# A change to a kernel

A Trainium2 kernel in raw Bass. Each change is traced through the code before it is run; then its result is given, and at the end why.

## The inputs

The reference program's inputs, by name, type and shape:

~~~text
L0_attn_hidden_states: float32 [8, 512, 128]
L0_attn_Wq: float32 [128, 128]
L0_attn_bq: float32 [128]
L0_attn_Wk: float32 [128, 128]
L0_attn_bk: float32 [128]
L0_attn_Wv: float32 [128, 128]
L0_attn_bv: float32 [128]
L0_attn_Wo: float32 [384, 128]
L0_attn_bo: float32 [128]
L0_attn_Wg: float32 [128, 3]
L0_attn_bg: float32 [3]
L0_attn_Wc: float32 [512, 128]
L0_attn_bc: float32 [128]
L0_attn_Ws: float32 [128, 1]
L0_attn_bs: float32 [1]
L0_ffn_Wq: float32 [1024, 128]
L0_ffn_keys: float32 [8, 32, 2, 64]
L0_ffn_W_down: float32 [8192, 128]
L0_ffn_W_up: float32 [8192, 128]
~~~

## The kernel

This version passes the check below. Parts that the changes do not touch are left out, as marked.

~~~python
from contextlib import ExitStack
import concourse.bass as bass
from concourse import mybir
from concourse.alu_op_type import AluOpType as ALU
F32 = mybir.dt.float32
BF16 = mybir.dt.bfloat16
ACT = mybir.ActivationFunctionType
AX_X = mybir.AxisListType.X
P = 128
RATIO = 4
SELECT_K = 64
WINDOW = 32
STEP_W = WINDOW // 2
N_HEADS = 16
# ... lines 15 to 55 left out
def program(nc, x, wq, bq, wk, bk, wv, bv, wo, bo, wg, bg, wc, bc, ws, bs,
            ffn_wq, ffn_keys, ffn_down, ffn_up, out):
    B, L, D = x.shape
    assert D == P and L % P == 0 and B % 2 == 0
    TB = L // P
    TILES = B * TB
    BLOCKS = L // RATIO
# ... lines 63 to 65 left out
    CS = BLOCKS + SELECT_K
    LAST = 2
    SCALE = float((D // N_HEADS) ** -0.5)
    HK = HEADS * KEYS
    assert TB == 4 and BLOCKS == P and TB * WKEYS + CS <= 512 and 2 * HK <= 512
    ctx = ExitStack()
    with ctx:
        def sb(name, shape, dt=F32):
            return ctx.enter_context(nc.sbuf_tensor(name, shape, dt))
        def bank(name):
            return ctx.enter_context(nc.psum_tensor(name, [P, 512], F32))
        def sem(name):
            return ctx.enter_context(nc.semaphore(name))
        sim_bank = [bank(f"sim{i}") for i in range(2)]
        scratch = [bank(f"scratch{i}") for i in range(2)]
        s_bank = bank("s_bank")
        out_bank = s_bank
        c_bank = bank("c_bank")
        f_bank = bank("f_bank")
        t_bank = bank("t_bank")
        side_bank = [c_bank, f_bank]
        z_bank = s_bank
        e_bank = s_bank
        last_c, last_f = sim_bank
        ident = sb("ident", [P, P])
        ones_row = sb("ones_row", [1, TB * P])
        rank_row = sb("rank_row", [P, SELECT_K])
        neg_half = sb("neg_half", [P, TILES])
        win_mask = sb("win_mask", [P, TB, WKEYS], BF16)
        ident16 = sb("ident16", [P, P], BF16)
        wq_sb, wk_sb, wv_sb = (sb(n, [P, D]) for n in ("wq_sb", "wk_sb", "wv_sb"))
        wc_sb = sb("wc_sb", [P, RATIO, D])
        wo_sb = sb("wo_sb", [P, 3, D])
        bq_sb, bqs_sb, bk_sb, bv_sb, bc_sb = (sb(n, [P, 1]) for n in ("bq_sb", "bqs_sb", "bk_sb", "bv_sb", "bc_sb"))
        bz_sb = sb("bz_sb", [4 * B, 1])
        fwq_sb = sb("fwq_sb", [P, HEADS, D])
        keys_sb = sb("keys_sb", [P, 2, P])
        keysT = sb("keysT", [P, HEADS, 2, KEYS])
        sim_w = sb("sim_w", [P, VECS * KEYS])
        down_sb = sb("down_sb", [P, 2, D])
        wup_sb = sb("wup_sb", [P, 2, D])
        part_id = sb("part_id", [P, 2, P])
        expert_of = sb("expert_of", [P, 2, TWO])
        downT = sb("downT", [P, TWO])
        rank_sum = sb("rank_sum", [P, HALF_H, CANDS])
        rank_first = sb("rank_first", [P, HALF_H])
# ... lines 112 to 118 stand in the diff
        unit_col = sb("unit_col", [P, TWO + 1])
        ahead = sb("ahead", [P, TWO])
        count_q32 = sb("count_q32", [P, TWO])
        count_q = sb("count_q", [P, TWO], BF16)
        count_s = sb("count_s", [P, TWO], BF16)
        zw_sb = sb("zw_sb", [P, 4])
        zw_rows = sb("zw_rows", [P, B, 4, B])
        up_sb = sb("up_sb", [TWO, D])
        x_sb = sb("x_sb", [P, TILES, D])
        xn_all = sb("xn_all", [P, TILES, D])
# ... lines 129 to 132 left out
        geluT = sb("geluT", [TWO, TILES * P])
        z_sb = sb("z_sb", [4 * B, L])
        gexp = sb("gexp", [P, 3, TB, B])
        gsig = sb("gsig", [P, 3, TILES])
        gexp1 = sb("gexp1", [P, 3, TILES])
        gpair, gall, gsum, gnorm = (sb(n, [P, TILES]) for n in ("gpair", "gall", "gsum", "gnorm"))
        gates = sb("gates", [P, 3, TB, B])
# ... lines 140 to 148 stand in the diff
        qw = sb("qw", [P, L])
        kw, vw = (sb(n, [P, WTOK]) for n in ("kw", "vw"))
        xsel = sb("xsel", [SELECT_K, D])
        csT = sb("csT", [P, CS])
        qcs, kcs, vcs = (sb(n, [P, CS]) for n in ("qcs", "kcs", "vcs"))
        vww = sb("vww", [WKEYS + 1, TB, D])
        vwc = sb("vwc", [P, 2, D])
# ... lines 156 to 160 left out
        p_cs = sb("p_cs", [P, CS])
        pT_win = sb("pT_win", [WKEYS + 1, TB, P])
        pT_cs = sb("pT_cs", [P, 2, P])
        spare = sb("spare", [P, 2, TB, D])
        sum2, nmean2, sq2, var2, rstd2, nmr2 = (
            sb(n, [P, TB]) for n in ("sum2", "nmean2", "sq2", "var2", "rstd2", "nmr2"))
        s_norm = [sb(f"s_norm{i}", [P, TB, D]) for i in range(2)]
# ... lines 168 to 175 left out
        sideT = sb("sideT", [P, L], BF16)
        squareT = sb("squareT", [P, L], BF16)
# ... lines 178 to 186 left out
        last_y = sb("last_y", [P, TB, D])
        st2 = sb("st2", [P, TB, 6])
        mv2 = sb("mv2", [P, TB, 2])
        c_sb = sb("c_sb", [TWO, L])
        actT = sb("actT", [TWO, L])
        tanh_f = sb("tanh_f", [P, TB, D])
        tanh1_f = sb("tanh1_f", [P, TB, D])
        half_f = sb("half_f", [P, TB, D])
        y1 = sb("y1", [P, TB, D])
        y3 = sb("y3", [P, TB, D])
        y_sb = sb("y_sb", [P, TB, D])
        x_in = [sem(f"x_in{i}") for i in range(4)]
        keys_in, fwq_in, zw_in, down_in, w_late = (
            sem(n) for n in ("keys_in", "fwq_in", "zw_in", "down_in", "w_late"))
        FWQ_DMAS, ZW_DMAS, DOWN_DMAS, LATE_DMAS = 2, 2 + 4, 2, 9 + TB + 1
        bqs_done = sem("bqs_done")
        consts, places = sem("consts"), sem("places")
        keysT_ready, keysT_out, fold_ready, sim_w_done, expert_of_done, experts_ready, experts_in = (
            sem(n) for n in ("keysT_ready", "keysT_out", "fold_ready", "sim_w_done", "expert_of_done", "experts_ready",
                             "experts_in"))
        gaps_step, gaps_of_done = sem("gaps_step"), sem("gaps_of_done")
        stats1, mean1, norm1_ready, xn_done = (
            sem("stats1"), sem("mean1"), sem("norm1_ready"), [sem("xn_done_even"), sem("xn_done_odd")])
        pool_step = sem("pool_step")
        xt_full, xt_out, side_full, side_out = (sem(n) for n in ("xt_full", "xt_out", "side_full", "side_out"))
        zw_done, z_ready, z_done, gate_ready = (sem(n) for n in ("zw_done", "z_ready", "z_done", "gate_ready"))
        unit_full, unit_out = sem("unit_full"), sem("unit_out")
        sim_ready, sim_top8, sim_used, top_done = sem("sim_ready"), sem("sim_top8"), sem("sim_used"), sem("top_done")
        topT_ready, topT_out, gap_ready, gap_out = (sem(n) for n in ("topT_ready", "topT_out", "gap_ready", "gap_out"))
        slot_gap_done, last8_done, past_done, side_done = (
            sem(n) for n in ("slot_gap_done", "last8_done", "past_done", "side_done"))
        ahead_done, count_q_done, count_full, count_in = (
            sem(n) for n in ("ahead_done", "count_q_done", "count_full", "count_in"))
        sideT_ready, sideT_out, square_done, count_ready = (
# ... lines 221 to 226 stand in the diff
            sem(n) for n in ("last_past", "last_square", "last_kept", "last_wgt"))
        late_act, last_act, last_norm, last_step, last_done = (
            sem(n) for n in ("late_act", "last_act", "last_norm", "last_step", "last_done"))
        last_moments = [sem("last_moments0"), sem("last_moments1")]
        act_done, f_ready, tanh_done, f_out = sem("act_done"), sem("f_ready"), sem("tanh_done"), sem("f_out")
        sel_step, rankT_ready, rankT_out, pick_done = (
            sem(n) for n in ("sel_step", "rankT_ready", "rankT_out", "pick_done"))
        away_done = sem("away_done")
        gate_exp, gate_step, gate_sig, gate_inv = (sem(n) for n in ("gate_exp", "gate_step", "gate_sig", "gate_inv"))
        s_ready, max_done, p_exp, rinv_done, rgate_done, p_scaled = (
            sem(n) for n in ("s_ready", "max_done", "p_exp", "rinv_done", "rgate_done", "p_scaled"))
        out_ready, sums2, mean2, squares2, norm2_step, norm2_ready, s_done = (
            sem(n) for n in ("out_ready", "sums2", "mean2", "squares2", "norm2_step", "norm2_ready", "s_done"))
        y_step, y_free, y_done, y_stored = sem("y_step"), sem("y_free"), sem("y_done"), sem("y_stored")
# ... lines 241 to 246 left out
        (U_QW, U_KW, U_VW, U_SEL, U_SELT, U_COMP, U_QK, U_V,
         U_VWW, U_VWC, U_PTW, U_PTC) = range(M_UNITS)
        def m_unit(b, k):
            if b == 0:
                k = {U_COMP: U_SEL, U_SEL: U_SELT, U_SELT: U_COMP}.get(k, k)
# ... lines 252 to 263 left out
        def _(sp):
# ... lines 265 to 280 left out
            for dst, src in ((bq_sb, bq), (bk_sb, bk), (bv_sb, bv), (bc_sb, bc)):
# ... lines 282 to 298 left out
            for k in range(TB // LAST):
                sp.wait_ge(last_done, k + 1)
                sp.dma_start(out_v[:, bass.ds(TILES - TB + LAST * k, LAST), :], last_y[:, bass.ts(k, LAST), :]
                             ).then_inc(y_stored, 16)
            sp.wait_ge(y_stored, 16 * (B - 1 + TB // LAST))
        @block.gpsimd
        def _(pool):
# ... lines 306 to 310 left out
            step(nc.gpsimd.memset(ident[:, :], 0.0))
            step(nc.gpsimd.affine_select(out=ident[:, :], in_=ident[:, :], compare_op=ALU.not_equal, fill=1.0,
# ... lines 313 to 315 left out
            nc.gpsimd.tensor_copy(ident16[:, :], ident[:, :])
# ... lines 317 to 319 left out
            nc.gpsimd.memset(zero_row[:, :], 0.0)
# ... lines 321 to 333 left out
            def place_constants():
# ... lines 335 to 340 left out
                nc.gpsimd.tensor_copy(unit_col[:, 0:TWO], ident[:, 0:TWO])
                nc.gpsimd.tensor_scalar(half_eye[:, :], ident[:, 0:B], 0.5, None, ALU.mult)
                nc.gpsimd.tensor_scalar(part_neg[:, :, :], part_id[:, :, 0:TWO], -1.0, None, ALU.mult)
                nc.gpsimd.tensor_scalar(own_block[:, :], ident[:, 0:TWO], OWN, None, ALU.mult)
# ... lines 345 to 410 left out
            def gelu_times_weights(b):
# ... lines 412 to 414 left out
                nc.gpsimd.tensor_tensor(actT[:, :], geluT[:, bass.ts(b, L)], c_sb[:, :],
# ... lines 416 to 433 left out
            def scale_probs(b):
# ... lines 435 to 443 left out
                nc.gpsimd.tensor_tensor(p_cs[:, 0:BLOCKS], p_cs[:, 0:BLOCKS],
                                        rgate[:, TB:TB + 1].to_broadcast([P, BLOCKS]), ALU.mult)
                nc.gpsimd.tensor_tensor(p_cs[0:SELECT_K, BLOCKS:CS], p_cs[0:SELECT_K, BLOCKS:CS],
                                        rgate[0:SELECT_K, TB + 1:TB + 2].to_broadcast([SELECT_K, SELECT_K]),
                                        ALU.mult).then_inc(p_scaled, 1)
            def norm2(b):
                pool.wait_ge(squares2, b + 1)
                nc.gpsimd.tensor_scalar(var2[:, :], sq2[:, :], 1.0 / D, 4e-6, ALU.mult, ALU.add).then_inc(norm2_step, 1)
# ... lines 452 to 460 left out
            def gate_attention(b):
# ... lines 462 to 465 left out
                nc.gpsimd.tensor_tensor(y3[:, :, :], y1[:, :, :], s_norm[b % 2][:, :, :],
# ... lines 467 to 472 left out
            def turn(n):
# ... lines 474 to 484 left out
                elif j == 1:
# ... lines 486 to 491 left out
                elif j == 2:
# ... lines 493 to 536 left out
            def last_variances(k):
                t = slice(LAST * k, LAST * k + LAST)
# ... lines 539 to 547 left out
        def _(act):
            act.dma_start(keys_sb[:, :, :], ffn_keys.rearrange("(t h) k s c -> (h k) t (s c)", t=2)).then_inc(keys_in, 16)
            for half in range(2):
                act.dma_start(fwq_sb[half * DKEY:(half + 1) * DKEY, :, :],
                              ffn_wq[bass.ts(half, HEADS * DKEY), :].rearrange("(h c) d -> c h d", h=HEADS)
                              ).then_inc(fwq_in, 16)
            def norm_rows(b):
                act.wait_ge(norm1_ready, 1 + [b0 <= b < b1 for b0, b1 in NORM_GROUPS].index(True))
                for t in range(TB * b, TB * b + TB):
                    last = nc.scalar.activation(xn_all[:, t, :], x_sb[:, t, :], ACT.Identity,
# ... lines 558 to 560 left out
            for at, length, i, j, di, dj in pair_runs(HALF_V):
                chosen = bass.AP(ident, (i * TOPK + j) % P, [[P, P], [0, 2], [di * TOPK + dj, length]])
# ... lines 563 to 589 left out
            def take_gaps(n):
                act.wait_ge(gap_ready, n + 1)
                if n >= 4:
                    act.wait_ge(drop_done, n - 3)
                nc.scalar.activation(gap[n % 4][:, :, :].rearrange("p h c -> p (h c)"), t_bank[:, 0:HEADS * CANDS],
                                     ACT.Copy).then_inc(gap_out, 1)
            for b in range(B):
                act.wait_ge(xt_full, b + 1)
                nc.scalar.activation(xT_all[:, bass.ts(b, L)], scratch[b % 2][:, :], ACT.Copy).then_inc(xt_out, 1)
# ... lines 599 to 613 left out
                if b == 5:
                    take_gaps(0)
            act.wait_ge(z_ready, 1)
            nc.scalar.activation(z_sb[:, :], z_bank[0:4 * B, :], ACT.Identity, bias=bz_sb[:, 0:1]).then_inc(z_done, 1)
            take_topT(1)
            side_of(0)
            take_gaps(1)
            act.wait_ge(count_full, 1)
            nc.scalar.activation(count_s[0:TWO + 1, :], c_bank[0:TWO + 1, P:P + TWO], ACT.Copy).then_inc(count_in, 1)
            for b in range(B):
                act.wait_ge(side_full, b + 1)
                nc.scalar.activation(geluT[:, bass.ts(b, L)], side_bank[b % 2][0:TWO, :],
                                     ACT.Gelu).then_inc(side_out, 1)
            act.wait_ge(w_late, 16 * LATE_DMAS)
            nc.scalar.activation(bqs_sb[:, :], bq_sb[:, :], ACT.Copy, scale=SCALE).then_inc(bqs_done, 1)
# ... lines 629 to 646 left out
            def unit(b, k, outs):
                act.wait_ge(unit_full, m_unit(b, k) + 1)
                for dst, cols, bias, scale in outs:
                    src = scratch[m_unit(b, k) % 2][0:dst.shape[0], cols:cols + dst.shape[1]]
                    if bias is None:
                        last = nc.scalar.activation(dst, src, ACT.Copy)
                    else:
                        last = nc.scalar.activation(dst, src, ACT.Identity, bias=bias[:, 0:1], scale=scale)
                last.then_inc(unit_out, 1)
            def row_sums(b):
                act.wait_ge(out_ready, b + 1)
                for j in range(TB):
                    last = nc.scalar.activation(spare[:, 0, j, :], out_bank[:, bass.ts(j, D)], ACT.Identity,
                                                accum_out=sum2[:, j:j + 1])
                last.then_inc(sums2, 1)
            def row_squares(b):
                act.wait_ge(sums2, b + 1)
                nc.scalar.activation(nmean2[:, :], sum2[:, :], ACT.Copy, scale=-1.0 / D).then_inc(mean2, 1)
                act.wait_ge(mean2, b + 1)
                for j in range(TB):
                    last = nc.scalar.activation(spare[:, 1, j, :], out_bank[:, bass.ts(j, D)], ACT.Square,
                                                bias=nmean2[:, j:j + 1], accum_out=sq2[:, j:j + 1])
                last.then_inc(squares2, 1)
            def norm_attention(b):
# ... lines 671 to 673 left out
                for j in range(TB):
                    last = nc.scalar.activation(s_norm[b % 2][:, j, :], out_bank[:, bass.ts(j, D)], ACT.Identity,
# ... lines 676 to 682 left out
            def silu_parts(b):
# ... lines 684 to 690 left out
                nc.scalar.activation(tanh1_f[:, :, :], tanh_f[:, :, :], ACT.Identity, bias=1.0).then_inc(f_out, 1)
            def take_queries(b):
                act.wait_ge(unit_full, m_unit(b, U_QW) + 1)
                overlap = bass.AP(scratch[U_QW % 2], 0, [[512, P], [STEP_W, L // WINDOW], [1, WINDOW]])
                nc.scalar.activation(qw[:, :].rearrange("p (w t) -> p w t", t=WINDOW), overlap, ACT.Identity,
                                     bias=bqs_sb[:, 0:1], scale=SCALE).then_inc(unit_out, 1)
            def take_window_values(b):
                unit(b, U_VWW, [(vww[0:WKEYS, :, :].rearrange("p t d -> p (t d)"), 0, None, 1.0)])
            def take_block_values(b):
                unit(b, U_VWC, [(vwc[:, :, :].rearrange("p t d -> p (t d)"), 0, None, 1.0)])
# ... lines 701 to 712 left out
            def last_silu(k):
                act.wait_ge(f_ready, B + k)
                if k == 0:
                    act.wait_ge(y_step, 2 * (B - 2) + 1)
                t = slice(LAST * k, LAST * k + LAST)
                f_v = (last_f if k else f_bank)[:, :].rearrange("p (t d) -> p t d", t=TB)[:, t, :]
                nc.scalar.activation(tanh_f[:, t, :], f_v, ACT.Tanh, scale=0.5)
                nc.scalar.activation(half_f[:, t, :], f_v, ACT.Copy, scale=0.5).then_inc(f_out, 1)
            def last_norms(k):
                act.wait_ge(last_moments[k], 5)
                for j in range(LAST * k, LAST * k + LAST):
                    half = nc.scalar.activation(s_norm[(B - 1) % 2][:, j, :], out_bank[:, bass.ts(j, D)], ACT.Identity,
                                                bias=nmr2[:, j:j + 1], scale=rstd2[:, j:j + 1])
                half.then_inc(last_norm, 1)
            def window_exps(b):
                act.wait_ge(max_done, b + 1)
                for g in range(TB):
                    nc.scalar.activation(p_win[:, g, :], s_bank[:, bass.ts(g, WKEYS)], ACT.Exp,
                                         bias=nmax[:, g:g + 1], accum_out=rsum[:, g:g + 1])
            def block_exps(b):
                nc.scalar.activation(p_cs[:, 0:BLOCKS], s_bank[:, TB * WKEYS:TB * WKEYS + BLOCKS], ACT.Exp,
                                     bias=nmax[:, TB:TB + 1], accum_out=rsum[:, TB:TB + 1])
                nc.scalar.activation(p_cs[0:SELECT_K, BLOCKS:CS],
                                     s_bank[0:SELECT_K, TB * WKEYS + BLOCKS:TB * WKEYS + CS], ACT.Exp,
                                     bias=nmax[0:SELECT_K, TB + 1:TB + 2],
                                     accum_out=rsum[0:SELECT_K, TB + 1:TB + 2]).then_inc(p_exp, 1)
            def take_window_probs(b):
                unit(b, U_PTW, [(pT_win[0:WKEYS, :, :].rearrange("p t q -> p (t q)"), 0, None, 1.0)])
            def take_block_probs(b):
                unit(b, U_PTC, [(pT_cs[:, 0, :], 0, None, 1.0),
# ... lines 743 to 758 left out
            def turn(n):
                b, j = divmod(n, TB)
                if j == 0:
                    unit(b - 1, U_V, [(vcs[:, :], 0, bv_sb, 1.0)])
# ... lines 763 to 769 left out
                    take_gaps(n - 1)
# ... lines 771 to 774 left out
                elif j == 1:
# ... lines 776 to 779 left out
                    take_gaps(n - 1)
# ... lines 781 to 787 left out
                elif j == 2:
                    out_by_of(n - 3)
                    side_of(n - 2)
                    unit(b, U_KW, [(kw[:, :], 0, bk_sb, 1.0)])
# ... lines 792 to 794 left out
                    take_gaps(n - 1)
                    row_squares(b - 1)
                    exps(n - 3)
                    unit(b, U_VW, [(vw[:, :], 0, bv_sb, 1.0)])
                else:
                    take_topT(n - 1)
                    out_by_of(n - 3)
                    unit(b, U_SEL, [(xsel[:, :], 0, None, 1.0)])
                    side_of(n - 2)
                    take_gaps(n - 1)
                    unit(b, U_SELT, [(csT[:, BLOCKS:CS], 0, None, 1.0)])
# ... lines 806 to 813 stand in the diff
            side_of(1)
            unit(0, U_KW, [(kw[:, :], 0, bk_sb, 1.0)])
            take_gaps(2)
            out_by_of(0)
# ... lines 818 to 826 stand in the diff
            for n in range(TB, TILES):
                turn(n)
# ... lines 829 to 836 stand in the diff
            unit(B - 1, U_V, [(vcs[:, :], 0, bv_sb, 1.0)])
            take_window_values(B - 1)
            side_of(TILES - 1)
            out_by_of(TILES - 2)
            take_sides(TILES - 1)
            last_squares()
            take_block_values(B - 1)
            take_window_probs(B - 1)
            take_block_probs(B - 1)
            silu_parts(B - 2)
# ... lines 847 to 854 stand in the diff
            def stats_of(src, st, mv, counter, before, done):
                for j in range(TB):
                    last = nc.vector.bn_stats(st[:, j, :], src(j))
                last.then_inc(counter, 1)
                dve.wait_ge(counter, before + 1)
                for j in range(TB):
                    last = nc.vector.bn_aggr(mv[:, j, :], st[:, j, :])
# ... lines 862 to 866 left out
            for at, length, i, j, di, dj in pair_runs():
                last = nc.vector.tensor_tensor(rank_sum[:, :, at:at + length],
                                               bass.AP(ident, i, [[P, P], [2 * TOPK, HALF_H], [di, length]]),
                                               bass.AP(ident, TOPK + j, [[P, P], [2 * TOPK, HALF_H], [dj, length]]),
                                               ALU.add)
            last.then_inc(gaps_step, 1)
            nc.vector.tensor_tensor(rank_first[:, :], bass.AP(ident, 0, [[P, P], [2 * TOPK, HALF_H]]),
                                    bass.AP(ident, TOPK, [[P, P], [2 * TOPK, HALF_H]]), ALU.add).then_inc(gaps_step, 1)
# ... lines 875 to 880 left out
            for half in range(2):
                c = slice(half * DKEY, (half + 1) * DKEY)
                last = nc.vector.tensor_copy(keysT[c, :, half, :], f_bank[c, 0:HK].rearrange("p (h k) -> p h k", k=KEYS))
# ... lines 884 to 956 left out
            def select_tokens(n):
# ... lines 958 to 977 left out
                chain(k, nc.vector.tensor_scalar(sel_mask[:, :], src[:, :], NO_SCORE, None, ALU.is_equal))
                k += 1
                chain(k, nc.vector.tensor_tensor_scan(sel_cnt[:, :], sel_mask[:, :], zero_row[0:B, :], 0.0,
# ... lines 981 to 990 left out
            def maxima(b):
                dve.wait_ge(s_ready, b + 1)
                nc.vector.tensor_reduce(nmax[:, 0:TB], s_bank[:, 0:TB * WKEYS].rearrange("p (g k) -> p g k", g=TB),
                                        AX_X, ALU.max, negate=True)
                nc.vector.tensor_reduce(nmax[:, TB:TB + 1], s_bank[:, TB * WKEYS:TB * WKEYS + BLOCKS], AX_X, ALU.max,
                                        negate=True)
                nc.vector.tensor_reduce(nmax[0:SELECT_K, TB + 1:TB + 2],
                                        s_bank[0:SELECT_K, TB * WKEYS + BLOCKS:TB * WKEYS + CS], AX_X, ALU.max,
                                        negate=True).then_inc(max_done, 1)
# ... lines 1000 to 1025 left out
            def turn(n):
                b, j = divmod(n, TB)
                if j == 0:
# ... lines 1029 to 1033 left out
                    maxima(b - 1)
# ... lines 1035 to 1041 left out
                elif j == 1:
# ... lines 1043 to 1053 left out
                elif j == 2:
# ... lines 1055 to 1082 left out
            def late_gelu():
                dve.wait_ge(c_ready, TILES - TB)
                dve.wait_ge(f_ready, B - 2)
                nc.vector.tensor_tensor(actT[:, :], geluT[:, bass.ts(B - 2, L)], c_bank[0:TWO, :],
# ... lines 1087 to 1092 left out
                                        ALU.subtract).then_inc(last_past, 1)
            def last_gelu(k):
                tiles = slice(LAST * k * P, (LAST * k + LAST) * P)
                bank = c_bank if k else last_c
                dve.wait_ge(c_ready, TILES - TB + LAST * (k + 1))
                if k == 0:
                    dve.wait_ge(f_ready, B - 1)
                nc.vector.tensor_tensor(actT[:, tiles], geluT[:, bass.ds(b * L + LAST * k * P, LAST * P)],
# ... lines 1101 to 1107 stand in the diff
                dve.wait_ge(last_moments[k], 1)
                for j in tiles:
                    last = nc.vector.bn_aggr(mv2[:, j, :], st2[:, j, :])
                last.then_inc(last_moments[k], 1)
            def last_means(k):
                t = slice(LAST * k, LAST * k + LAST)
                dve.wait_ge(last_moments[k], 4)
                nc.vector.scalar_tensor_tensor(nmr2[:, t], mv2[:, t, 0], -1.0, rstd2[:, t],
                                               ALU.mult, ALU.mult).then_inc(last_moments[k], 1)
            def last_weigh(m):
# ... lines 1118 to 1122 left out
            def last_gate(k):
                t = slice(LAST * k, LAST * k + LAST)
# ... lines 1125 to 1129 left out
            def last_finish(k):
                t = slice(LAST * k, LAST * k + LAST)
                dve.wait_ge(last_step, 2 * k + 1)
                dve.wait_ge(last_norm, k + 1)
                if k == 0:
                    dve.wait_ge(y_done, B - 1)
                nc.vector.tensor_tensor(y3[:, t, :], y1[:, t, :], s_norm[b % 2][:, t, :], ALU.mult).then_inc(last_step, 1)
                dve.wait_ge(last_step, 2 * k + 2)
# ... lines 1138 to 1146 stand in the diff
            inverse_row_sums(b)
            last_past_of(n)
            invert_sums(n - 2)
            dve.wait_ge(count_ready, n + 1)
            nc.vector.scalar_tensor_tensor(last_drop[:, :, :].rearrange("p h c -> p (h c)"),
                                           t_bank[:, 0:HEADS * CANDS], OUT_SCALE,
                                           gap[n % 4][:, :, :].rearrange("p h c -> p (h c)"),
                                           ALU.mult, ALU.max).then_inc(last_kept, 1)
            invert_sums(n - 1)
# ... lines 1156 to 1168 stand in the diff
        @block.tensor
        def _(pe):
            mm = nc.tensor.matmul
            def transpose_keys():
                pe.wait_ge(keys_in, 16)
                for t in range(2):
                    last = nc.tensor.transpose(f_bank[:, bass.ts(t, P)], keys_sb[:, t, :], ident[:, :])
                last.then_inc(keysT_ready, 1)
            def fold_weights():
                pe.wait_ge(fwq_in, 16 * FWQ_DMAS)
                pe.wait_ge(keysT_out, 1)
                for h in range(HEADS):
                    last = mm(sim_bank[1][:, bass.ts(h, 2 * KEYS)], fwq_sb[:, h, :],
                              keysT[:, h, :, :].rearrange("p s k -> p (s k)"), start=True, stop=True)
                last.then_inc(fold_ready, 1)
            def fill(u, after=None):
# ... lines 1185 to 1188 left out
                return scratch[u % 2]
            def transpose_rows(b):
# ... lines 1191 to 1193 left out
                for j in range(TB):
                    last = nc.tensor.transpose(scratch[b % 2][:, bass.ts(j, P)], xn_all[:, TB * b + j, :], ident[:, :])
                last.then_inc(xt_full, 1)
            def logits(b):
                pe.wait_ge(xt_out, b + 1)
                return mm(z_bank[0:4 * B, :], zw_rows[:, b, :, :].rearrange("p g r -> p (g r)"),
                          xT_all[:, bass.ts(b, L)], start=(b == 0), stop=(b == B - 1))
            def hidden(b):
                if b >= 2:
                    pe.wait_ge(side_out, b - 1)
                mm(side_bank[b % 2][0:TWO, :], downT[:, :], xT_all[:, bass.ts(b, L)],
                   start=True, stop=True).then_inc(side_full, 1)
            def scores(n):
# ... lines 1207 to 1209 left out
                mm(sim_bank[n % 2][:, :], xT_all[:, bass.ts(n, P)], sim_w[:, :],
                   start=True, stop=True).then_inc(sim_ready, 1)
            def top_columns(n):
# ... lines 1213 to 1215 left out
                for k in range(2):
                    last = nc.tensor.transpose(
                        t_bank[:, bass.ts(k, P)],
                        top[n % 2][:, bass.ts(k, HALF_V), :].rearrange("p v r -> p (v r)"), ident[:, :])
                last.then_inc(topT_ready, 1)
            def pair_gaps(n):
                pe.wait_ge(topT_out, n + 1)
                for k in range(2):
                    last = mm(t_bank[:, bass.ts(k, HALF_H * CANDS)], topT[:, bass.ts(k, P)],
                              gaps_of[:, :, :].rearrange("p h c -> p (h c)"), start=True, stop=True)
                last.then_inc(gap_ready, 1)
            def transpose_sides(n):
# ... lines 1228 to 1231 left out
                elif n >= 1:
                    pe.wait_ge(out_by_done, n)
                for k in range(HEADS // 2):
                    last = mm(dst[0:TWO, bass.ts(k, P)], side[:, 2 * k:2 * k + 2, :].rearrange("p h c -> p (h c)"),
                              ident16[:, :], start=True, stop=True)
                last.then_inc(sideT_ready, 1)
            def count_places(n):
# ... lines 1239 to 1244 left out
                for k in range(HEADS // 2):
                    o = dst[:, bass.ts(k, TWO)]
                    mm(o, sideT[0:TWO + 1, bass.ts(k, P)], count_s[0:TWO + 1, :], start=True, stop=False)
                    last = mm(o, squareT[0:TWO, bass.ts(k, P)], count_q[0:TWO, :], start=False, stop=True)
                last.then_inc(count_ready, 1)
            def expert_weights(n):
                dst = last_c if TILES - TB <= n < TILES - LAST else c_bank
                if n == TILES - TB:
                    pe.wait_ge(sim_used, 2 * (TILES - 1))
                elif n == TILES - LAST:
                    pe.wait_ge(late_act, 1)
                elif n >= TB and n % TB == 0:
                    pe.wait_ge(c_out, n // TB)
                o = dst[0:TWO, bass.ts(n % TB, P)]
                if n < TILES - LAST:
                    pe.wait_ge(wgt2_done, n + 1)
                    last = nc.tensor.transpose(o, wgt2[n % 2][:, :, :].rearrange("p h c -> p (h c)"), ident[:, :])
                else:
                    pe.wait_ge(last_wgt, n - (TILES - LAST) + 1)
                    for h in range(0, HEADS, 2):
                        last = mm(o, wgt[n % 2][:, h:h + 2, :].rearrange("p h c -> p (h c)"),
                                  ident[:, :], start=(h == 0), stop=(h == HEADS - 2))
                last.then_inc(c_ready, 1)
            def experts_out(b):
                pe.wait_ge(act_done, b + 1)
                pe.wait_ge(p_exp, b + 2)
                for j in range(TB):
                    last = mm(e_bank[:, bass.ts(j, D)], actT[:, bass.ts(j, P)], up_sb[:, :], start=True, stop=True)
                last.then_inc(f_ready, 1)
            def last_experts(ready, tiles, dst):
                pe.wait_ge(*ready)
                for j in tiles:
                    last = mm(dst[:, bass.ts(j, D)], actT[:, bass.ts(j, P)], up_sb[:, :], start=True, stop=True)
                last.then_inc(f_ready, 1)
            def project_window(b, k, w):
                o = fill(m_unit(b, k))
                mm(o[:, 0:WTOK], w[:, :], xT_all[:, bass.ds(b * L, WTOK)],
                   start=True, stop=True).then_inc(unit_full, 1)
            def project_blocks(b):
                o = fill(m_unit(b, U_COMP))
                rows = xT_all[:, bass.ts(b, L)].rearrange("p (c r) -> p r c", r=RATIO)
                for r in range(RATIO):
                    last = mm(o[:, 0:BLOCKS], wc_sb[:, r, :], rows[:, r, :], start=(r == 0), stop=(r == RATIO - 1))
                last.then_inc(unit_full, 1)
            def project_selected(b):
                pe.wait_ge(pick_done, b + 1)
                o = fill(m_unit(b, U_SEL))
                for j in range(TB):
                    last = mm(o[0:SELECT_K, 0:D], pick[:, j, :],
# ... lines 1294 to 1296 left out
            def transpose_selected(b):
                o = fill(m_unit(b, U_SELT), m_unit(b, U_SEL))
                nc.tensor.transpose(o[:, 0:SELECT_K], xsel[:, :], ident[0:SELECT_K, 0:SELECT_K]).then_inc(unit_full, 1)
            def project_pairs(b):
                u = m_unit(b, U_QK)
                o = fill(u, u - 1)
                mm(o[:, 0:CS], wq_sb[:, :], csT[:, :], start=True, stop=True)
                mm(o[:, CS:2 * CS], wk_sb[:, :], csT[:, :], start=True, stop=True).then_inc(unit_full, 1)
            def project_values(b):
                o = fill(m_unit(b, U_V))
                mm(o[:, 0:CS], wv_sb[:, :], csT[:, :], start=True, stop=True).then_inc(unit_full, 1)
            def attention_scores(b):
                pe.wait_ge(unit_out, m_unit(b, U_QK) + 1)
# ... lines 1310 to 1313 left out
                mm(s_bank[:, 0:TB * WKEYS], ident16[:, :], win_mask[:, :, :].rearrange("p g k -> p (g k)"),
                   start=True, stop=False)
                for g in range(TB):
                    k0 = g * WPT * STEP_W
                    mm(s_bank[:, bass.ts(g, WKEYS)], qw[:, bass.ts(g, P)], kw[:, k0:k0 + WKEYS],
                       start=False, stop=(g == TB - 1))
                c0 = TB * WKEYS
                mm(s_bank[:, c0:c0 + BLOCKS], qcs[:, 0:BLOCKS], kcs[:, 0:BLOCKS], start=True, stop=True)
                mm(s_bank[0:SELECT_K, c0 + BLOCKS:c0 + CS], qcs[:, BLOCKS:CS], kcs[:, BLOCKS:CS],
                   start=True, stop=True).then_inc(s_ready, 1)
            def values_out(b):
                o = fill(m_unit(b, U_VWW))
                for g in range(TB):
                    k0 = g * WPT * STEP_W
                    last = mm(o[0:WKEYS, bass.ts(g, D)], vw[:, k0:k0 + WKEYS], wo_sb[:, WIN, :], start=True, stop=True)
                last.then_inc(unit_full, 1)
            def block_values_out(b):
                o = fill(m_unit(b, U_VWC))
                mm(o[:, 0:D], vcs[:, 0:BLOCKS], wo_sb[:, COMP, :], start=True, stop=True)
                mm(o[0:SELECT_K, D:2 * D], vcs[:, BLOCKS:CS], wo_sb[:, SEL, :], start=True, stop=True).then_inc(unit_full, 1)
            def transpose_window_probs(b):
                pe.wait_ge(p_scaled, b + 1)
                o = fill(m_unit(b, U_PTW))
                for g in range(TB):
                    last = nc.tensor.transpose(o[0:WKEYS, bass.ts(g, P)], p_win[:, g, :], ident[:, :])
                last.then_inc(unit_full, 1)
            def transpose_block_probs(b):
                o = fill(m_unit(b, U_PTC))
                nc.tensor.transpose(o[:, 0:P], p_cs[:, 0:BLOCKS], ident[:, :])
                nc.tensor.transpose(o[0:SELECT_K, P:P + SELECT_K], p_cs[0:SELECT_K, BLOCKS:CS],
                                    ident[0:SELECT_K, 0:SELECT_K]).then_inc(unit_full, 1)
            def attention_out(b, tiles=range(TB)):
                if 0 in tiles:
                    pe.wait_ge(unit_out, m_unit(b, U_PTC) + 1)
                    if b >= 1:
                        pe.wait_ge(f_out, min(b, B - 2))
                for j in tiles:
                    o = out_bank[:, bass.ts(j, D)]
                    mm(o, ident[:, :], xn_all[:, bass.ds(b * TB + j, 1), :].rearrange("p a d -> p (a d)"),
                       start=True, stop=False)
                    if j == 0:
                        mm(o, pT_cs[:, 0, :], vwc[:, 0, :], start=False, stop=False)
                        mm(o, pT_cs[0:SELECT_K, 1, :], vwc[0:SELECT_K, 1, :], start=False, stop=False)
# ... lines 1357 to 1362 stand in the diff
                    project_values(b - 1)
                    top_columns(n - 1)
                    attention_scores(b - 1)
                    transpose_sides(n - 2)
                    pair_gaps(n - 1)
                    values_out(b - 1)
                    scores(n + 1)
                    block_values_out(b - 1)
                    expert_weights(n - 4)
                    count_places(n - 2)
                elif j == 1:
# ... lines 1374 to 1376 left out
                    pair_gaps(n - 1)
# ... lines 1378 to 1382 left out
                    expert_weights(n - 4)
                    project_window(b, U_KW, wk_sb)
                    count_places(n - 2)
                elif j == 2:
                    attention_out(b - 1, range(2))
                    top_columns(n - 1)
                    attention_out(b - 1, range(2, TB))
                    transpose_sides(n - 2)
                    pair_gaps(n - 1)
# ... lines 1392 to 1394 left out
                    expert_weights(n - 4)
                else:
                    if n + 1 in tiles:
                        scores(n + 1)
                    top_columns(n - 1)
                    project_selected(b)
                    pair_gaps(n - 1)
# ... lines 1402 to 1415 stand in the diff
                pe.wait_ge(down_in, 16 * DOWN_DMAS)
                pe.wait_ge(expert_of_done, 1)
                pe.wait_ge(places, PLACES)
                for k in range(2):
                    mm(c_bank[:, 0:TWO], down_sb[:, k, :], expert_of[:, k, :], start=(k == 0), stop=(k == 1))
                for k in range(2):
                    mm(c_bank[0:TWO, P:P + TWO], part_id[:, k, 0:TWO], expert_of[:, k, :], start=(k == 0), stop=False)
                for k in range(2):
                    mm(c_bank[0:TWO, P:P + TWO], expert_of[:, k, :], part_neg[:, k, :], start=False, stop=(k == 1))
                for k in range(2):
                    last = mm(c_bank[0:TWO, 2 * P:3 * P], expert_of[:, k, :], wup_sb[:, k, :],
                              start=(k == 0), stop=(k == 1))
                last.then_inc(experts_ready, 1)
            def places_matrix():
                pe.wait_ge(count_q_done, 1)
                o = c_bank[0:TWO + 1, P:P + TWO]
                mm(o, rank_col[0:TWO, :], count_q32[0:TWO, :], start=True, stop=False)
                mm(o, unit_col[0:TWO, :], own_block[0:TWO, :], start=False, stop=True).then_inc(count_full, 1)
            def transpose_gates():
                pe.wait_ge(z_done, 1)
                for t in range(TB):
                    last = nc.tensor.transpose(z_bank[:, bass.ts(t, 4 * B)], z_sb[:, bass.ts(t, P)],
                                               ident[0:4 * B, 0:4 * B])
# ... lines 1439 to 1446 stand in the diff
            transpose_rows(1)
            pe.wait_ge(zw_done, 1)
            for b in range(B):
                product = logits(b)
                if b == 0:
                    scores(1)
                if b == 2:
# ... lines 1454 to 1456 left out
                if b == 4:
                    pe.wait_ge(gaps_of_done, 1)
                    pair_gaps(0)
# ... lines 1460 to 1464 left out
            pair_gaps(1)
# ... lines 1466 to 1473 left out
            pe.wait_ge(w_late, 16 * LATE_DMAS)
            project_window(0, U_QW, wq_sb)
            transpose_sides(0)
            top_columns(2)
            project_window(0, U_KW, wk_sb)
            pair_gaps(2)
            count_places(0)
# ... lines 1481 to 1489 stand in the diff
            for n in range(TB, TILES):
                turn(n)
# ... lines 1492 to 1500 stand in the diff
            block_values_out(b)
            count_places(TILES - 2)
            transpose_sides(TILES - 1)
            transpose_window_probs(b)
# ... lines 1505 to 1516 stand in the diff
        "L0_attn_bv", "L0_attn_Wo", "L0_attn_bo", "L0_attn_Wg", "L0_attn_bg", "L0_attn_Wc", "L0_attn_bc",
        "L0_attn_Ws", "L0_attn_bs", "L0_ffn_Wq", "L0_ffn_keys", "L0_ffn_W_down", "L0_ffn_W_up"]
def kernel(**inputs):
    import numpy as np
    import concourse.bacc as bacc
    from concourse.bass_utils import run_bass_kernel_spmd
    nc = bacc.Bacc("TRN2", target_bir_lowering=False, num_devices=1)
# ... lines 1524 to 1533 left out
~~~

## The check

Each version is built for the chip and then run in the instruction-level simulator with its race detector on. The run must end, and the outputs must be finite and agree with the reference within bounds. A version can fail by a data race, a semaphore race, a deadlock, NaN or inf, wrong values, a read of memory that it has not written, or a refusal by the build. The simulator fills memory that was never written with NaN and refuses most reads of bytes that still belong to an earlier tile.

## Change 1, to the kernel above

~~~diff
--- before.py
+++ after.py
@@ -112,7 +112,7 @@
         gaps_of = sb("gaps_of", [P, HALF_H, CANDS])
         part_neg = sb("part_neg", [P, 2, TWO])
         half_col = sb("half_col", [P, 1])
-        half_eye = sb("half_eye", [P, B])
+        half_eye = sb("half_eye", [P, B], BF16)
         neg_block = sb("neg_block", [P, TWO])
         own_block = sb("own_block", [P, TWO])
         rank_col = sb("rank_col", [P, TWO + 1])
@@ -140,9 +140,9 @@
         sel_a = sb("sel_a", [B, L])
         sel_b = sb("sel_b", [B, L])
         sel_m = sb("sel_m", [B, 8])
-        sel_mask = sb("sel_mask", [B, L])
-        sel_cnt = sb("sel_cnt", [B, L])
-        zero_row = sb("zero_row", [B, L])
+        sel_mask = sb("sel_mask", [B, L], BF16)
+        sel_cnt = sb("sel_cnt", [B, L], BF16)
+        zero_row = sb("zero_row", [B, L], BF16)
         rankT = sb("rankT", [P, TB, B])
         pick = sb("pick", [P, TB, SELECT_K])
         away = sb("away", [P, TB, SELECT_K])
@@ -221,6 +221,7 @@
             sem(n) for n in ("sideT_ready", "sideT_out", "square_done", "count_ready"))
         out_by_done, drop_done, prob_done, sum_done, rden_done = (
             sem(n) for n in ("out_by_done", "drop_done", "prob_done", "sum_done", "rden_done"))
+        half_out = sem("half_out")
         wgt_done, wgt4_done, wgt2_done, c_ready, c_out = (
             sem(n) for n in ("wgt_done", "wgt4_done", "wgt2_done", "c_ready", "c_out"))
         last_past, last_square, last_kept, last_wgt = (
@@ -806,8 +807,11 @@
                     take_sides(n - 2)
                     norm_attention(b - 1)
                     unit(b, U_COMP, [(csT[:, 0:BLOCKS], 0, bc_sb, 1.0)])
+                    if n == TILES - 1:
+                        unit(b, U_QK, [(qcs[:, :], 0, bqs_sb, SCALE), (kcs[:, :], CS, bk_sb, 1.0)])
                     exps(n - 3)
-                    unit(b, U_QK, [(qcs[:, :], 0, bqs_sb, SCALE), (kcs[:, :], CS, bk_sb, 1.0)])
+                    if n < TILES - 1:
+                        unit(b, U_QK, [(qcs[:, :], 0, bqs_sb, SCALE), (kcs[:, :], CS, bk_sb, 1.0)])
             take_queries(0)
             take_topT(2)
             take_sides(0)
@@ -818,9 +822,9 @@
             unit(0, U_VW, [(vw[:, :], 0, bv_sb, 1.0)])
             take_sides(1)
             exps(0)
-            unit(0, U_COMP, [(csT[:, 0:BLOCKS], 0, bc_sb, 1.0)])
             take_rank()
             pick_matrix(0)
+            unit(0, U_COMP, [(csT[:, 0:BLOCKS], 0, bc_sb, 1.0)])
             unit(0, U_SEL, [(xsel[:, :], 0, None, 1.0)])
             unit(0, U_SELT, [(csT[:, BLOCKS:CS], 0, None, 1.0)])
             unit(0, U_QK, [(qcs[:, :], 0, bqs_sb, SCALE), (kcs[:, :], CS, bk_sb, 1.0)])
@@ -829,8 +833,8 @@
             take_topT(TILES - 1)
             out_by_of(TILES - 3)
             side_of(TILES - 2)
+            take_gaps(TILES - 1)
             window_exps(B - 1)
-            take_gaps(TILES - 1)
             take_sides(TILES - 2)
             block_exps(B - 1)
             last_exps(TILES - 3)
@@ -847,8 +851,8 @@
             last_exps(TILES - 2)
             last_exps(TILES - 1)
             last_silu(0)
+            last_norms(0)
             last_silu(1)
-            last_norms(0)
             last_norms(1)
         @block.vector
         def _(dve):
@@ -1101,7 +1105,10 @@
                                         bank[0:TWO, tiles], ALU.mult).then_inc(last_act, 1)
             def last_stats(k):
                 tiles = range(LAST * k, LAST * k + LAST)
-                dve.wait_ge(out_ready, B)
+                if k == 0:
+                    dve.wait_ge(half_out, 1)
+                else:
+                    dve.wait_ge(out_ready, B)
                 for j in tiles:
                     last = nc.vector.bn_stats(st2[:, j, :], out_bank[:, bass.ts(j, D)])
                 last.then_inc(last_moments[k], 1)
@@ -1138,9 +1145,9 @@
                 nc.vector.tensor_tensor(last_y[:, t, :], y3[:, t, :],
                                         x_sb[:, TB * b + LAST * k:TB * b + LAST * (k + 1), :],
                                         ALU.add).then_inc(last_done, 1)
-            maxima(b)
             late_gelu()
             invert_sums(n - 3)
+            maxima(b)
             gaps_of_pairs(n)
             gaps_of_thirds(n)
             last_gaps(n)
@@ -1156,13 +1163,13 @@
             last_weigh(n - 1)
             invert_sums(n)
             last_weigh(n)
+            last_stats(0)
             last_gelu(0)
-            last_stats(0)
             last_stats(1)
+            last_means(0)
             last_gelu(1)
-            last_means(0)
+            last_means(1)
             last_gate(0)
-            last_means(1)
             last_finish(0)
             last_gate(1)
             last_finish(1)
@@ -1357,6 +1364,8 @@
                     last = mm(o, pT_win[:, j, :], vww[:, j, :], start=False, stop=True)
                 if TB - 1 in tiles:
                     last.then_inc(out_ready, 1)
+                elif b == B - 1:
+                    last.then_inc(half_out, 1)
             def turn(n):
                 b, j = divmod(n, TB)
                 if j == 0:
@@ -1402,14 +1411,17 @@
                     transpose_selected(b)
                     transpose_sides(n - 2)
                     project_blocks(b)
+                    if n == TILES - 1:
+                        project_pairs(b)
                     count_places(n - 2)
-                    project_pairs(b)
+                    if n < TILES - 1:
+                        project_pairs(b)
                     expert_weights(n - 4)
             def transpose_ranks():
                 pe.wait_ge(sel_step, 2 * (SELECT_K // 8) + 2)
                 for t in range(TB):
                     o = c_bank[:, bass.ts(t, B)]
-                    mm(o, sel_cnt[:, bass.ts(t, P)], ident[0:B, 0:B], start=True, stop=False)
+                    mm(o, sel_cnt[:, bass.ts(t, P)], ident16[0:B, 0:B], start=True, stop=False)
                     last = mm(o, sel_mask[:, bass.ts(t, P)], half_eye[0:B, :], start=False, stop=True)
                 last.then_inc(rankT_ready, 1)
             def expert_parts():
@@ -1439,8 +1451,8 @@
                 last.then_inc(gate_ready, 1)
             pe.wait_ge(consts, 2)
             transpose_keys()
+            fold_weights()
             transpose_rows(0)
-            fold_weights()
             pe.wait_ge(xt_out, 1)
             pe.wait_ge(sim_w_done, 1)
             scores(0)
@@ -1481,9 +1493,9 @@
             scores(4)
             project_window(0, U_VW, wv_sb)
             transpose_sides(1)
-            project_blocks(0)
             count_places(1)
             transpose_ranks()
+            project_blocks(0)
             project_selected(0)
             transpose_selected(0)
             project_pairs(0)
@@ -1492,9 +1504,9 @@
             b = B - 1
             top_columns(TILES - 1)
             attention_scores(b)
+            pair_gaps(TILES - 1)
             transpose_sides(TILES - 2)
             project_values(b)
-            pair_gaps(TILES - 1)
             values_out(b)
             pe.wait_ge(sim_used, 2 * TILES)
             last_experts((late_act, 1), range(TB), last_f)
@@ -1505,12 +1517,13 @@
             transpose_block_probs(b)
             count_places(TILES - 1)
             expert_weights(TILES - 4)
+            attention_out(b, range(LAST))
             expert_weights(TILES - 3)
-            attention_out(b)
+            attention_out(b, range(LAST, TB))
             expert_weights(TILES - 2)
-            expert_weights(TILES - 1)
             pe.wait_ge(out_by_done, TILES - 1)
             last_experts((last_act, 1), range(LAST), f_bank)
+            expert_weights(TILES - 1)
             pe.wait_ge(f_out, B - 1)
             last_experts((last_act, 2), range(LAST, TB), last_f)
 _INS = ["L0_attn_hidden_states", "L0_attn_Wq", "L0_attn_bq", "L0_attn_Wk", "L0_attn_bk", "L0_attn_Wv",
~~~

### Trace

1. Hunks in diff order.
   - `half_eye`, `sel_mask`, `sel_cnt`, `zero_row` become BF16 in SBUF.
   - New semaphore `half_out`.
   - ACT turn: at `n == TILES - 1`, `unit(b, U_QK, ...)` moves before `exps(n-3)` (scratch, `qcs`, `kcs`).
   - ACT start: `unit(0, U_COMP)` moves after `take_rank()`, `pick_matrix(0)`.
   - ACT tail: `take_gaps(TILES - 1)` (`t_bank`) moves before `window_exps`; `last_norms(0)` (`out_bank`) before `last_silu(1)`.
   - DVE: `last_stats(0)` waits `half_out` instead of `out_ready`; `maxima(b)` moves after `late_gelu` and `invert_sums(n-3)`; the final stats, gelu and means calls are reordered.
   - PE `attention_out` increments `half_out` when the last batch's first half ends.
   - PE: `project_pairs` is earlier in the last turn; `ident16` is used in `transpose_ranks`; `fold_weights` precedes `transpose_rows(0)`; `project_blocks(0)` is later; `pair_gaps(TILES-1)` is earlier; `attention_out` is split around `expert_weights(TILES-3)`; `expert_weights(TILES-1)` follows the first `last_experts`.

2. Are the BF16 operands legal and exact? `sel_cnt` pairs with `ident16[0:B, 0:B]`, and `sel_mask` with `half_eye`; both matmuls are BF16 on both sides. Mask values are 0 and 1. The scan counts selected places, nominally up to SELECT_K = 64, and BF16 holds integers to 256. The 0.5 in `half_eye` is exact, and the product accumulates in FP32 PSUM. `zero_row` is written by `nc.gpsimd.memset(zero_row[:, :], 0.0)`. The rest of the scan call is left out. Whether the builder objects to a scan output in BF16 is not shown, so a small doubt remains.

3. Are `ident16` and `half_eye` written before PE reads them? `transpose_sides(0)` and `transpose_sides(1)` use `ident16[:, :]` before `transpose_ranks` on the same queue. `expert_parts` contains `pe.wait_ge(places, PLACES)`, which concerns the block of `place_constants` that writes `half_eye`. No new writer is involved.

4. Startup. `fold_weights` needs `fwq_in` and `keysT_out`; the DVE copy into `keysT` reads `f_bank` from `transpose_keys`, which still comes first. Its bank is `sim_bank[1]`, while `transpose_rows(0)` writes `scratch[0]`, so banks differ. The DVE lines before the copy are partly left out; nothing printed makes it wait for `transpose_rows(0)`.
   For b = 0, `m_unit` maps COMP to slot 3, SEL to 4 and SELT to 5. ACT drains COMP, SEL, SELT, and PE fills COMP, SEL, SELT. PE issues `transpose_ranks` first and ACT does `take_rank` first, so neither waits for the unit behind it. `transpose_ranks` writes `c_bank`, not scratch. No cycle.

5. Last turn, n = TILES-1, j = 3. PE issues `project_blocks`, `project_pairs`, `count_places(n-2)`. ACT issues `take_sides(n-2)`, COMP, QK, `exps(n-3)`. `transpose_sides(n-2)` already precedes on PE, so `take_sides` is fed. QK on ACT needs only PE's earlier `project_pairs`, and `count_places` needs the sides taken earlier. The guards `n < TILES - 1` and `n == TILES - 1` issue each unit exactly once. The unit counters keep their order.

6. Tail before the softmax. PE issues `top_columns`, `attention_scores(b)`, `pair_gaps`; ACT runs `take_topT(TILES-1)` before `take_gaps(TILES-1)`. `pair_gaps` waits `topT_out`, so it completes. `take_gaps` also waits `drop_done >= TILES-4`, for tiles 0 to TILES-5. The drop lines are left out; nothing printed ties that count to `maxima(B-1)`.
   DVE runs `late_gelu` first: `c_ready >= TILES-TB` is met by `expert_weights(TILES-5)` in PE's last turn. It also needs `f_ready >= B-2`. Neither depends on `max_done`. No deadlock is visible.

7. Final waits. PE order is A = `attention_out` tiles 0,1; `expert_weights(TILES-3)`; C = tiles 2,3; `expert_weights(TILES-2)`; `last_experts((last_act, 1), ...)`; `expert_weights(TILES-1)`; `last_experts((last_act, 2), ...)`.
   DVE order is `last_weigh(n)`, stats 0, gelu 0, stats 1, means 0, gelu 1, means 1. Gelu 0 waits `c_ready >= TILES-2`, reached by `expert_weights(TILES-3)`. Stats 1 waits `out_ready >= B`, reached by C. Gelu 1 waits `c_ready >= TILES`, reached after the first `last_experts`, which needs only gelu 0. No cycle. `half_out` is incremented once: turn calls reach batch B-2 at most, and the second half takes the first branch of the `if`.

8. Does `last_norms(0)` earlier on ACT clash with DVE? It waits `last_moments[0] >= 5`, made by `last_means(0)`, issued after `last_stats(1)` on DVE, a strict FIFO queue. DVE's reads of `out_bank` therefore precede it, and C has completed too because stats 1 waited `out_ready`. `last_silu(0)`, still first, contains `act.wait_ge(y_step, 2 * (B - 2) + 1)`, which covers reuse of `s_norm`. This closes.

9. Does the new early read of `out_bank` clash with PE? `out_bank = s_bank` is one `[P, 512]` FP32 tensor, 2 KiB per partition: exactly one bank. With D = 128, tiles 0,1 are columns 0..255 and tiles 2,3 are columns 256..511, on all 128 partitions. A ends with `last.then_inc(half_out, 1)`. DVE then runs `nc.vector.bn_stats(st2[:, j, :], out_bank[:, bass.ts(j, D)])` for j = 0, 1.
   PE goes on to C, whose first matmul into tile 2 waits neither for `last_moments[0]` nor for any other later DVE event: `if 0 in tiles` is false, and between lies only `pe.wait_ge(wgt2_done, n + 1)` for TILES-3.
   The bytes are disjoint, so the data dependence of tiles 0,1 is satisfied by `half_out`. The bank is not: the Trainium skill's PSUM page states that a TensorE write and a VectorE read in the same bank and quadrant at once raise PSUM_COLLISION even at disjoint columns, and that hardware does not arbitrate.

10. Could another chain order C before stats 0? DVE must pass `last_weigh(n-1)` and `last_weigh(n)` first. These feed `expert_weights(TILES-2)` and `(TILES-1)`, which PE issues after C; that direction is DVE to PE. `count_ready` for TILES-1 comes from PE before A. No printed DVE wait between them is met by a PE instruction after C. In the old order, `dve.wait_ge(out_ready, B)` closed exactly this, since `out_ready` follows tile 3.
    In time, DVE may arrive after C if `last_weigh(n)` is slow, so overlap is not certain; the missing order is.

11. Does the rest of the kernel tolerate such sharing? The tail splits halves by bank: `last_c` against `c_bank`, `f_bank` against `last_f`. So gelu 0 reads a bank that PE is not filling, and `last_silu(0)` likewise. The new half-read of `out_bank` is the one place printed without that separation.

12. Weighing. Reorderings, counters and BF16 counts close on printed lines, apart from the scan's build check. The standing fault is step 9: DVE reads of tiles 0,1 and PE writes of tiles 2,3 in one PSUM bank, with no order between them. The forecast is a PSUM bank conflict; a pass stays possible if the detector judges by bytes or by actual overlap and DVE arrives late.

Verdict before the run: it fails with a data race (chance of passing: 36 in 100).

### Result

The version failed with a data race.

~~~text
PsumBankConflict: PSUM bank conflict (core 0): DVE READ(s_bank) and the earlier PE WRITE(s_bank) both use PSUM bank 4, partitions 0-31, and nothing orders them: the earlier instruction is PE instruction #1034 and engine DVE is only synchronized with PE instructions through #1029.
Prior Instruction I-6581 :  PE Matmult out=[dt.float32@s_bank_set+384:[[512, 128], [1, 128]]] in=[dt.float32@vww_set+384:[[512, 81], [1, 128]], dt.float32@pT_win_set+384:[[512, 81], [1, 128]]] start_tensor_calc=False stop_tensor_calc=True tile_size=(128, 128) tile_position=(0, 0)  update:S[out_ready]++1
Current Instruction I-4973 : DVE BNStats wait:S[half_out]>=1 out=[dt.float32@st2_set:[[24, 128], [1, 6]]] in=[dt.float32@s_bank_set:[[512, 128], [1, 128]]] 
~~~

## Trying a fix

Step 9 found it, and step 10 the missing order. PE #1029 ends the half that increments `half_out`; #1034, bumping `out_ready`, writes tile 3 (`s_bank` offset 384) unordered with BNStats on tile 0. PE must wait for `last_moments[0]`, which keeps the early statistics.

~~~diff
--- before.py
+++ after.py
@@ -1520,4 +1520,5 @@
             attention_out(b, range(LAST))
             expert_weights(TILES - 3)
+            pe.wait_ge(last_moments[0], 1)
             attention_out(b, range(LAST, TB))
             expert_weights(TILES - 2)
~~~

The second BNStats of `last_stats(0)` raises `last_moments[0]` to 1, so both reads finish before PE writes tiles 2 and 3. Later increments follow the counted one, through DVE's own wait. The new risk is a cycle: `last_weigh(n)` precedes those statistics, and its left-out lines might wait on later PE work. The printed inputs all come earlier: `count_ready` for the last tile precedes the first half. `last_norms(0)` still follows `last_stats(1)`, so a pass is likely. Chance of passing: 88 in 100.

The patched version passed the check.

The run confirms that `pe.wait_ge(last_moments[0], 1)` orders PE's second half behind DVE's first statistics without a deadlock; the patched version was not run on a chip. The patch cures the fault and keeps `half_out`. It gives up overlap: tiles 2 and 3, and all PE work after them, now wait for statistics that follow `last_weigh(n)`. Making `last_stats(0)` wait for `out_ready` again would also mend it, without early statistics.

## Why change 1 failed

The deciding rule is on the Trainium skill's PSUM page: two engines may not touch one bank and quadrant at once, even at disjoint columns. Before the change, `dve.wait_ge(out_ready, B)` put both halves before any read.

A run on a chip would go wrong when the accesses overlap: the page reports PSUM_COLLISION and wrong data in colliding reads, with no arbitration. The version was not run on a chip.

The trace in hindsight. Step 9 decided it, and step 10 correctly found no other chain ordering those writes before the first stats. The pass that step 12 left open, with DVE arriving late, is ruled out: the check asks for an order, not for an overlap in time.

Step 7 is false where it says the first `last_experts` "needs only gelu 0": `pe.wait_ge(out_by_done, TILES - 1)` also stands before it. By its name that count comes from ACT's `out_by_of`, whose lines are left out. The absence of a cycle is unaffected: `out_by_of(TILES - 2)` comes before the last silus, and the patched version, which keeps this wait, ran to its end.

Step 6 is too broad where it says that neither wait of `late_gelu` depends on `max_done`: `f_ready >= B-2` needs `experts_out(B - 3)`, which waits `p_exp` at B-1, and `block_exps` raises `p_exp` only after `max_done` has counted batch B-2. It does not need the moved `maxima(B-1)`, so the conclusion holds.

The doubt in step 2 about a BF16 scan output is settled: the version was built and ran. Steps 3, 4 and 6 leaned on left-out lines; the patched version keeps those edits and passed.

To carry over. When a wait on a whole PSUM tensor is split so that a reader on another engine starts after part of it, check whether the remaining writes fall in the same bank and quadrant; disjoint columns do not separate them, so they need another bank, another quadrant or an ordering wait.
